# Start-up of the pipeline: tile 0's conditioned activations split over two PSUM banks, reordered first steps on the vector and tensor engines, longer PE warm-up

A Trainium2 kernel in raw Bass, reviewed for correctness before it was run.

## The reference

~~~python
import numpy as np
import jax
import jax.numpy as jnp
def _softmax(x, axis=-1):
    return jax.nn.softmax(x, axis=axis)
def _gelu(x):
    return jax.nn.gelu(x, approximate=True)
def _silu(x):
    return jax.nn.silu(x)
def _sigmoid(x):
    return jax.nn.sigmoid(x)
def _layernorm(x, axis=-1, eps=1e-05):
    m = jnp.mean(x, axis=axis, keepdims=True)
    v = jnp.var(x, axis=axis, keepdims=True)
    return (x - m) / jnp.sqrt(v + eps)
def _scatter_add(tgt, idx, src, axis=0):
    return tgt.at[idx].add(src)
def _segment_sum(src, seg, n):
    return jax.ops.segment_sum(src, seg, n)
kernel_name = 'mk_adaln_ffn_d1_seqx_r8_4db4c5'
def setup_inputs(seed: int=0):
    np.random.seed(seed)
    _w = jnp.asarray
    def _rec_inputs():
        import jax
        import jax.numpy as jnp
        _rk = jax.random.key(seed)
        x = -7.109e-05 + 0.9999 * jax.random.normal(jax.random.fold_in(_rk, 1), (64, 32, 512), jnp.float32)
        _lenS = 32 - jax.random.randint(jax.random.fold_in(_rk, 7), (64,), 0, max(1, 32 // 4) + 1, jnp.int32)
        _lenS2 = 32 - jax.random.randint(jax.random.fold_in(_rk, 8), (64,), 0, max(1, 32 // 4) + 1, jnp.int32)
        itok_B_0_15 = jax.random.randint(jax.random.fold_in(_rk, 11), (64,), 0, 16, jnp.int32)
        return (x, itok_B_0_15)
    x, itok_B_0_15 = _rec_inputs()
    def _L0_cond_setup():
        import jax, jax.numpy as jnp
        import numpy as np
        B, C, T = (64, 32, 512)
        S, D = (16, 32)
        key = jax.random.key(seed)
        k1, k2, k3 = jax.random.split(key, 3)
        x = jax.random.normal(k1, (B, C, T), dtype=jnp.float32)
        condition = jax.random.randint(k2, (B,), 0, S, dtype=jnp.int64)
        bound = float(np.sqrt(6.0 / C))
        weights = jax.random.uniform(k3, (S, C, D), dtype=jnp.float32, minval=-bound, maxval=bound)
        return {'x': x, 'condition': condition, 'weights': weights}
    _L0_cond_all = _L0_cond_setup()
    _L0_cond_in = {k: v for k, v in _L0_cond_all.items() if k in ('weights',)}
    del _L0_cond_all
    def _L0_ffn_setup():
        import jax, jax.numpy as jnp
        import numpy as np
        BATCH, TOK, DIM, OUT = (4, 256, 512, 512)
        E, R, TOP_K = (8, 16, 2)
        SCALING = 16.0 / R
        key = jax.random.key(seed)
        ks = jax.random.split(key, 6)
        return {'x': jax.random.normal(ks[0], (BATCH, TOK, DIM), dtype=jnp.float32), 'W_base': jax.random.normal(ks[1], (OUT, DIM), dtype=jnp.float32) / np.sqrt(DIM), 'b_base': jax.random.normal(ks[2], (OUT,), dtype=jnp.float32) * 0.01, 'W_gate': jax.random.normal(ks[3], (E, DIM), dtype=jnp.float32) * 0.01, 'A': jax.random.normal(ks[4], (E, R, DIM), dtype=jnp.float32) / np.sqrt(DIM), 'B': jax.random.normal(ks[5], (OUT, OUT // OUT * R * 0 + R), dtype=jnp.float32)[None].repeat(E, 0) * 0.0 + jax.random.normal(ks[5], (E, OUT, R), dtype=jnp.float32) * 0.02}
    _L0_ffn_all = _L0_ffn_setup()
    _L0_ffn_in = {k: v for k, v in _L0_ffn_all.items() if k in ('W_base', 'b_base', 'W_gate', 'A', 'B')}
    del _L0_ffn_all
    return {'x': x, 'itok_B_0_15': itok_B_0_15, 'L0_cond_weights': _L0_cond_in['weights'], 'L0_ffn_W_base': _L0_ffn_in['W_base'], 'L0_ffn_b_base': _L0_ffn_in['b_base'], 'L0_ffn_W_gate': _L0_ffn_in['W_gate'], 'L0_ffn_A': _L0_ffn_in['A'], 'L0_ffn_B': _L0_ffn_in['B']}
def reference(x, itok_B_0_15, L0_cond_weights, L0_ffn_W_base, L0_ffn_b_base, L0_ffn_W_gate, L0_ffn_A, L0_ffn_B):
    import jax
    import jax.numpy as jnp
    def _L0_cond_ref(x, condition, weights):
        import jax, jax.numpy as jnp
        import numpy as np
        B, C, T = (64, 32, 512)
        S, D = (16, 32)
        W = weights[condition]
        return jnp.einsum('bct,bcd->bdt', x, W)
    def _L0_ffn_ref(x, W_base, b_base, W_gate, A, B):
        import jax, jax.numpy as jnp
        import numpy as np
        BATCH, TOK, DIM, OUT = (4, 256, 512, 512)
        E, R, TOP_K = (8, 16, 2)
        SCALING = 16.0 / R
        result = jnp.einsum('bnd,od->bno', x, W_base) + b_base
        logits = jnp.einsum('bnd,ed->bne', x, W_gate)
        probs = jax.nn.softmax(logits.astype(jnp.float32), axis=-1)
        top_p, top_i = jax.lax.top_k(probs, TOP_K)
        top_p = top_p / jnp.sum(top_p, axis=-1, keepdims=True)
        top_p = top_p.astype(x.dtype)
        route_w = jnp.sum(jax.nn.one_hot(top_i, E, dtype=x.dtype) * top_p[..., None], axis=-2)
        h = jnp.einsum('bnd,erd->bner', x, A)
        hw = h * route_w[..., None]
        delta = jnp.einsum('bner,eor->bno', hw, B)
        return result + delta * SCALING
    x = x + _L0_ffn_ref(_L0_cond_ref(x, itok_B_0_15, L0_cond_weights), L0_ffn_W_base, L0_ffn_b_base, L0_ffn_W_gate, L0_ffn_A, L0_ffn_B)
    return x
_drawn_inputs = setup_inputs
def setup_inputs(seed=0):
    import zlib
    import numpy as np
    out = dict(_drawn_inputs(seed))
    spreads = {}
    factors = {'L0_ffn_b_base': 8.0}
    for name, (base, spread) in spreads.items():
        noise = np.random.default_rng([zlib.crc32(name.encode()), seed]).standard_normal(out[name].shape)
        drawn = base * np.exp(spread * noise) if base else spread * noise
        out[name] = jnp.asarray(drawn.astype(out[name].dtype))
    for name, factor in factors.items():
        out[name] = (out[name] * factor).astype(out[name].dtype)
    return out
~~~

## The kernel before

This version passed the check below.

~~~python
import concourse.bass as bass
from concourse import mybir
from contextlib import ExitStack
def adaln_ffn_kernel(
    nc: bass.Bass,
    x: bass.AP,
    cond: bass.AP,
    cond_w: bass.AP,
    w_all: bass.AP,
    b_lora: bass.AP,
    bias: bass.AP,
    out: bass.AP,
):
    f32 = mybir.dt.float32
    f32r = mybir.dt.float32r
    i32 = mybir.dt.int32
    u32 = mybir.dt.uint32
    ALU = mybir.AluOpType
    ACT = mybir.ActivationFunctionType
    P = 128
    BATCHES, C, D = x.shape
    Q = P // C
    TILES = BATCHES // Q
    CHUNKS = D // P
    RANKS = b_lora.shape[0]
    E = w_all.shape[1] - D - RANKS
    R = RANKS // E
    OUT = D
    BASE, H, G = OUT // 2, RANKS // 2, E // 2
    HALF = BASE + H
    ALL = 2 * HALF + E
    SIDE = H + E
    PAIRS = TILES // 2
    LAST = TILES - 1
    STEPS = 3 * CHUNKS
    TURN_AT, LORA_AT = 4, 9
    WARM_UP = 9
    x_tiles = x.rearrange("(t q) c n -> t (q c) n", q=Q)
    out_tiles = out.rearrange("(t q) c n -> t (q c) n", q=Q)
    w_chunks = w_all.rearrange("(c p) n -> c p n", p=P)
    ctx = ExitStack()
    with ctx:
        def sb(name, shape, dt=f32):
            return ctx.enter_context(nc.sbuf_tensor(name, shape, dt))
        def ps(name):
            return ctx.enter_context(nc.psum_tensor(name, [P, 512], f32))
        def sem(name):
            return ctx.enter_context(nc.semaphore(name))
        x_in = [sb(f"x_in{i}", [P, D]) for i in range(2)]
        xb_all = sb("xb_all", [P, TILES * D])
        w_raw = sb("w_raw", [P, CHUNKS, ALL])
        w_hi = sb("w_hi", [P, CHUNKS, ALL], f32r)
        w_lo = sb("w_lo", [P, CHUNKS, ALL], f32r)
        b_raw = sb("b_raw", [P, OUT])
        b_hi = sb("b_hi", [P, OUT], f32r)
        b_lo = sb("b_lo", [P, OUT], f32r)
        bias_sb = sb("bias_sb", [P, OUT])
        warm = sb("warm", [P, 512], mybir.dt.bfloat16)
        ident = sb("ident", [P, P])
        diag_mask = sb("diag_mask", [P, Q, C])
        channel = sb("channel", [P, 1], i32)
        expert_ids = sb("expert_ids", [P, E])
        cond_sb = sb("cond_sb", [P, TILES], i32)
        row_ids = sb("row_ids", [P, TILES], i32)
        row_now = [sb(f"row_now{i}", [P, 1], i32) for i in range(2)]
        mixw = [sb(f"mixw{i}", [P, C]) for i in range(2)]
        mix = [sb(f"mix{i}", [P, Q, C]) for i in range(2)]
        y_hi = [sb(f"y_hi{i}", [P, D], f32r) for i in range(2)]
        y_lo = [sb(f"y_lo{i}", [P, D], f32r) for i in range(2)]
        hw = [sb(f"hw{i}", [P, RANKS]) for i in range(2)]
        hwT_hi = [sb(f"hwT_hi{i}", [P, P], f32r) for i in range(2)]
        hwT_lo = [sb(f"hwT_lo{i}", [P, P], f32r) for i in range(2)]
        top = sb("top", [P, 8])
        top_ids = sb("top_ids", [P, 8], u32)
        one_hot = sb("one_hot", [P, 2, E])
        second = sb("second", [P, 1])
        total = sb("total", [P, 1])
        weight = sb("weight", [P, 1])
        route = sb("route", [P, E])
        y_ps = [ps(f"y_ps{i}") for i in range(2)]
        main_ps = [ctx.enter_context(nc.psum_tensor(f"main_ps{i}", [P, 2, 512], f32)) for i in range(2)]
        hwT_ps = [ps(f"hwT_ps{i}") for i in range(2)]
        x_landed = [sem(f"x_landed{i}") for i in range(2)]
        cond_landed = sem("cond_landed")
        w_landed = [sem(f"w_landed{c}") for c in range(CHUNKS)]
        b_landed = sem("b_landed")
        bias_landed = sem("bias_landed")
        mixw_landed = [sem(f"mixw_landed{i}") for i in range(2)]
        warm_ready = sem("warm_ready")
        channel_ready = sem("channel_ready")
        cleared = sem("cleared")
        mask_ready = sem("mask_ready")
        experts_ready = sem("experts_ready")
        ident_ready = sem("ident_ready")
        rows_ready = sem("rows_ready")
        row_staged = sem("row_staged")
        mix_ready = sem("mix_ready")
        xb_ready = sem("xb_ready")
        w_hi_ready = sem("w_hi_ready")
        w_lo_ready = sem("w_lo_ready")
        b_hi_ready = sem("b_hi_ready")
        b_lo_ready = sem("b_lo_ready")
        y_done = sem("y_done")
        y_hi_ready = sem("y_hi_ready")
        y_lo_ready = sem("y_lo_ready")
        main_done = sem("main_done")
        top_ready = sem("top_ready")
        ids_ready = sem("ids_ready")
        one_hot_ready = sem("one_hot_ready")
        second_ready = sem("second_ready")
        total_ready = sem("total_ready")
        weight_ready = sem("weight_ready")
        hw_ready = sem("hw_ready")
        hwT_done = sem("hwT_done")
        hwT_hi_ready = sem("hwT_hi_ready")
        hwT_lo_ready = sem("hwT_lo_ready")
        base_done = sem("base_done")
        result_ready = sem("result_ready")
        stored = sem("stored")
        def cols(buf, t):
            return buf[:, bass.ds(t * D, D)]
        def over_tiles(eng, step):
            for slot in range(2):
                step(slot, slot, 0)
            with eng.Fori(1, PAIRS - 1) as pair:
                for slot in range(2):
                    step(pair * 2 + slot, slot, pair)
            for slot in range(2):
                step(TILES - 2 + slot, slot, PAIRS - 1)
        def known(t):
            return isinstance(t, int)
        def held(eng, value):
            return value if known(value) else eng.to_reg(value)
        def at_least(t, n):
            return t >= n if known(t) else True
        def exists(t, ahead):
            return t + ahead < TILES if known(t) else True
        block = ctx.enter_context(nc.Block())
        @block.sync
        def _(sp):
            def load_x(t, slot, pair):
                if at_least(t, 2):
                    sp.wait_ge(y_done, t - 1)
                    sp.wait_ge(xb_ready, t - 1)
                sp.dma_start(x_in[slot][:, :], x_tiles[t, :, :]).then_inc(x_landed[slot], 16)
            def load_w(c):
                sp.dma_start(w_raw[:, c, :], w_chunks[c, :, :]).then_inc(w_landed[c], 16)
            def store(t, slot, pair):
                sp.wait_ge(result_ready, t + 1)
                sp.dma_start(out_tiles[t, :, :], cols(xb_all, t)).then_inc(stored, 16)
            sp.dma_start(cond_sb[:, :], cond).then_inc(cond_landed, 16)
            load_x(0, 0, 0)
            load_w(0)
            sp.wait_ge(rows_ready, 1)
            load_w(1)
            load_x(1, 1, 0)
            load_w(2)
            load_w(3)
            sp.dma_start(b_raw[:, :], b_lora).then_inc(b_landed, 16)
            sp.dma_start(bias_sb[:, :], bias.to_broadcast([P, OUT])).then_inc(bias_landed, 16)
            LEAD = 4
            for t in range(2, LEAD):
                load_x(t, t % 2, t // 2)
            with sp.Fori(0, (TILES - LEAD) // 2) as pair:
                for slot in range(2):
                    load_x(pair * 2 + LEAD + slot, slot, pair + LEAD // 2)
                    store(pair * 2 + slot, slot, pair)
            for t in range(TILES - LEAD, LAST):
                store(t, t % 2, t // 2)
            for half in range(2):
                n = slice(half * BASE, (half + 1) * BASE)
                sp.wait_ge(result_ready, LAST + half + 1)
                sp.dma_start(out_tiles[LAST, :, n], cols(xb_all, LAST)[:, n]).then_inc(stored, 16)
            sp.wait_ge(stored, 16 * (TILES + 1))
        @block.gpsimd
        def _(pool):
            for q in range(Q):
                last = pool.iota(channel[q * C:(q + 1) * C, :], [[0, 1]], base=0, channel_multiplier=1)
            last.then_inc(channel_ready, 1)
            def gather(t, slot):
                if known(t):
                    ids = row_ids[:, t:t + 1]
                    if t >= 2:
                        pool.wait_ge(mix_ready, t - 1)
                else:
                    ids = row_now[slot][:, :]
                    count = held(pool, t - 3)
                    pool.wait_ge(mix_ready, t - 1)
                    pool.tensor_copy(ids, row_ids[:, bass.ds(t, 1)]).then_inc(row_staged, 1)
                    pool.wait_ge(rows_ready, 1)
                    pool.wait_ge(row_staged, count)
                pool.indirect_dma_start(mixw[slot][:, :], None, cond_w,
                                        bass.IndirectOffsetOnAxis(ids, 0))\
                    .then_inc(mixw_landed[slot], 16)
            pool.wait_ge(rows_ready, 1)
            gather(0, 0)
            gather(1, 1)
            pool.memset(diag_mask[:, :, :], 0.0).then_inc(cleared, 1)
            pool.memset(ident[:, :], 0.0).then_inc(cleared, 1)
            pool.wait_ge(cleared, 2)
            for q in range(Q):
                last = pool.memset(diag_mask[q * C:(q + 1) * C, q, :], 1.0)
            last.then_inc(mask_ready, 1)
            pool.wait_ge(mask_ready, 1)
            pool.affine_select(out=ident[:, :], in_=ident[:, :], compare_op=ALU.not_equal, fill=1.0,
                               base=0, pattern=[[-1, P]], channel_multiplier=1).then_inc(ident_ready, 1)
            pool.wait_ge(ident_ready, 1)
            pool.iota(expert_ids[:, :], [[1, E]], base=0, channel_multiplier=0,
                      allow_small_or_imprecise_dtypes=True).then_inc(experts_ready, 1)
            def prepare(t, slot, pair):
                if exists(t, 2):
                    gather(t + 2, slot)
                if not at_least(t, 1):
                    pool.wait_ge(bias_landed, 16)
                pool.wait_ge(x_landed[slot], pair * 16 + 16)
                pool.tensor_tensor(cols(xb_all, t), x_in[slot][:, :], bias_sb[:, :], ALU.add)\
                    .then_inc(xb_ready, 1)
            over_tiles(pool, prepare)
        @block.scalar
        def _(act):
            def split_w(c):
                act.wait_ge(w_landed[c], 16)
                act.activation(w_hi[:, c, :], w_raw[:, c, :], ACT.Copy).then_inc(w_hi_ready, 1)
            def split_y(t, slot):
                act.wait_ge(y_done, t + 1)
                if at_least(t, 2):
                    act.wait_ge(main_done, t - 1)
                act.activation(y_hi[slot][:, :], y_ps[slot][:, :], ACT.Copy).then_inc(y_hi_ready, 1)
            def exp_second(t):
                act.wait_ge(top_ready, t + 1)
                act.activation(second[:, :], top[:, 0:1], ACT.Exp, bias=top[:, 1:2], scale=-1.0)\
                    .then_inc(second_ready, 1)
            def split_hwT(t, slot):
                act.wait_ge(hwT_done, t + 1)
                if at_least(t, 2):
                    act.wait_ge(base_done, t - 1)
                act.activation(hwT_hi[slot][:, :], hwT_ps[slot][:, 0:P], ACT.Copy)\
                    .then_inc(hwT_hi_ready, 1)
            split_w(0)
            split_w(1)
            split_y(0, 0)
            split_w(2)
            split_w(3)
            act.wait_ge(b_landed, 16)
            act.activation(b_hi[:, :], b_raw[:, :], ACT.Copy).then_inc(b_hi_ready, 1)
            def step(t, slot, pair):
                if at_least(t, 1):
                    exp_second(t - 1)
                if exists(t, 1):
                    split_y(t + 1, 1 - slot)
                if at_least(t, 1):
                    split_hwT(t - 1, 1 - slot)
            over_tiles(act, step)
            exp_second(TILES - 1)
            split_hwT(TILES - 1, 1)
        @block.vector
        def _(dve):
            dve.memset(warm[:, :], 0.0).then_inc(warm_ready, 1)
            dve.wait_ge(cond_landed, 16)
            dve.wait_ge(channel_ready, 1)
            dve.scalar_tensor_tensor(out=row_ids[:, :], in0=cond_sb[:, :], scalar=float(C),
                                     in1=channel[:, 0:1].to_broadcast([P, TILES]),
                                     op0=ALU.mult, op1=ALU.add).then_inc(rows_ready, 1)
            def select(t, slot, pair):
                dve.wait_ge(mixw_landed[slot], pair * 16 + 16)
                dve.tensor_tensor(mix[slot][:, :, :], mixw[slot][:, :].unsqueeze(1).to_broadcast([P, Q, C]),
                                  diag_mask[:, :, :], ALU.mult).then_inc(mix_ready, 1)
            def low_w(c):
                dve.wait_ge(w_hi_ready, c + 1)
                dve.tensor_tensor(w_lo[:, c, :], w_raw[:, c, :], w_hi[:, c, :].bitcast(f32),
                                  ALU.subtract).then_inc(w_lo_ready, 1)
            def low_y(t, slot):
                dve.wait_ge(y_hi_ready, t + 1)
                dve.tensor_tensor(y_lo[slot][:, :], y_ps[slot][:, :], y_hi[slot][:, :].bitcast(f32),
                                  ALU.subtract).then_inc(y_lo_ready, 1)
            def route_tile(t, slot, h=None, logits=None):
                if h is None:
                    h, logits = main_ps[slot][:, :, BASE:HALF], main_ps[slot][:, 1, HALF:HALF + E]
                count = held(dve, t + 1)
                dve.wait_ge(experts_ready, 1)
                dve.wait_ge(main_done, count)
                dve.max(top[:, :], logits).then_inc(top_ready, 1)
                dve.wait_ge(experts_ready, 1)
                dve.wait_ge(top_ready, count)
                dve.max_index(top_ids[:, :], top[:, :], logits).then_inc(ids_ready, 1)
                dve.wait_ge(ids_ready, t + 1)
                dve.tensor_tensor(one_hot[:, :, :],
                                  expert_ids[:, :].unsqueeze(1).to_broadcast([P, 2, E]),
                                  top_ids[:, 0:2].unsqueeze(2).to_broadcast([P, 2, E]),
                                  ALU.is_equal).then_inc(one_hot_ready, 1)
                dve.wait_ge(second_ready, t + 1)
                dve.tensor_scalar(total[:, :], second[:, :], 1.0, None, ALU.add).then_inc(total_ready, 1)
                dve.wait_ge(one_hot_ready, t + 1)
                if at_least(t, 1):
                    dve.wait_ge(hw_ready, t)
                dve.scalar_tensor_tensor(out=route[:, :], in0=one_hot[:, 1, :], scalar=second[:, 0:1],
                                         in1=one_hot[:, 0, :], op0=ALU.mult, op1=ALU.add)
                dve.wait_ge(total_ready, t + 1)
                dve.reciprocal(weight[:, :], total[:, :]).then_inc(weight_ready, 1)
                dve.wait_ge(weight_ready, t + 1)
                dve.scalar_tensor_tensor(
                    out=hw[slot][:, :].rearrange("p (h e r) -> p h e r", h=2, e=G),
                    in0=h.rearrange("p h (e r) -> p h e r", e=G),
                    scalar=weight[:, 0:1],
                    in1=route[:, :].rearrange("p (h e) -> p h e", h=2).unsqueeze(3).to_broadcast([P, 2, G, R]),
                    op0=ALU.mult, op1=ALU.mult).then_inc(hw_ready, 1)
            def low_hwT(t, slot):
                dve.wait_ge(hwT_hi_ready, t + 1)
                dve.tensor_tensor(hwT_lo[slot][:, :], hwT_ps[slot][:, 0:P], hwT_hi[slot][:, :].bitcast(f32),
                                  ALU.subtract).then_inc(hwT_lo_ready, 1)
            def finish(t, slot):
                dve.wait_ge(base_done, t + 1)
                dve.wait_ge(xb_ready, t + 1)
                tile = cols(xb_all, t).rearrange("p (h n) -> p h n", h=2)
                dve.tensor_tensor(tile, main_ps[slot][:, :, 0:BASE], tile, ALU.add)\
                    .then_inc(result_ready, 1)
            dve.wait_ge(mask_ready, 1)
            select(0, 0, 0)
            low_w(0)
            select(1, 1, 0)
            low_w(1)
            low_y(0, 0)
            low_w(2)
            low_w(3)
            dve.wait_ge(b_hi_ready, 1)
            dve.tensor_tensor(b_lo[:, :], b_raw[:, :], b_hi[:, :].bitcast(f32), ALU.subtract)\
                .then_inc(b_lo_ready, 1)
            dve.wait_ge(experts_ready, 1)
            def step(t, slot, pair):
                if at_least(t, 1):
                    route_tile(t - 1, 1 - slot)
                if exists(t, 2):
                    select(t + 2, slot, pair + 1)
                if at_least(t, 1):
                    low_hwT(t - 1, 1 - slot)
                if exists(t, 1):
                    low_y(t + 1, 1 - slot)
                if known(t) and t == LAST:
                    side = y_ps[0][:, 0:2 * SIDE].rearrange("p (h n) -> p h n", h=2)
                    route_tile(LAST, 1, side[:, :, 0:H], side[:, 1, H:SIDE])
                if at_least(t, 1):
                    finish(t - 1, 1 - slot)
            over_tiles(dve, step)
            low_hwT(LAST, 1)
            dve.wait_ge(xb_ready, TILES)
            for half in range(2):
                n = slice(half * BASE, (half + 1) * BASE)
                dve.wait_ge(base_done, LAST + half + 1)
                dve.tensor_tensor(cols(xb_all, LAST)[:, n], main_ps[1][:, half, 0:BASE],
                                  cols(xb_all, LAST)[:, n], ALU.add).then_inc(result_ready, 1)
        @block.tensor
        def _(pe):
            def mix_tile(t, slot, pair):
                pe.wait_ge(mix_ready, t + 1)
                pe.wait_ge(x_landed[slot], pair * 16 + 16)
                if at_least(t, 2):
                    pe.wait_ge(y_lo_ready, t - 1)
                for c in range(CHUNKS):
                    f = slice(c * P, (c + 1) * P)
                    last = pe.matmul(y_ps[slot][:, f], x_in[slot][:, f], mix[slot][:, :, :],
                                     start=True, stop=True)
                last.then_inc(y_done, 1)
            def operands(n, c, slot):
                y, w = ((y_hi, w_hi), (y_hi, w_lo), (y_lo, w_hi))[n]
                return y[slot][:, c * P:(c + 1) * P], w[:, c, :]
            def side_columns(w):
                first = w[:, BASE:BASE + SIDE]
                return bass.AP(first.tensor, first.offset, [first.ap[0], [HALF, 2], [1, SIDE]])
            def main(t, slot, passes):
                for i in passes:
                    c, n = divmod(i, 3)
                    if not at_least(t, 1) and n == 0:
                        pe.wait_ge(w_lo_ready, c + 1)
                    y, w = operands(n, c, slot)
                    for half in range(2):
                        n_cols = HALF + half * E
                        last = pe.matmul(main_ps[slot][:, half, 0:n_cols], y,
                                         w[:, half * HALF:half * HALF + n_cols],
                                         start=i == 0, stop=i == STEPS - 1)
                if i == STEPS - 1:
                    last.then_inc(main_done, 1)
            def turn(t, slot):
                pe.wait_ge(hw_ready, t + 1)
                if at_least(t, 2):
                    pe.wait_ge(hwT_lo_ready, t - 1)
                pe.transpose(hwT_ps[slot][:, 0:P], hw[slot][:, :], ident[:, :]).then_inc(hwT_done, 1)
            def lora(t, slot, by_half=False):
                pe.wait_ge(hwT_lo_ready, t + 1)
                parts = ((hwT_hi, b_hi), (hwT_hi, b_lo), (hwT_lo, b_hi))
                order = [(n, half) for n in range(3) for half in range(2)]
                if by_half:
                    order.sort(key=lambda x: x[1])
                for n, half in order:
                    h, w = parts[n]
                    last = pe.matmul(main_ps[slot][:, half, 0:BASE], h[slot][:, :],
                                     w[:, half * BASE:(half + 1) * BASE],
                                     start=False, stop=n == 2, skip_group_check=True)
                    if (n, half) == order[-1] or by_half and n == 2:
                        last.then_inc(base_done, 1)
            pe.wait_ge(warm_ready, 1)
            for _ in range(WARM_UP):
                pe.matmul(hwT_ps[1][:, :], warm[:, 0:P], warm[:, :], start=True, stop=True)
            mix_tile(0, 0, 0)
            pe.wait_ge(ident_ready, 1)
            def begin(t, slot, pair):
                if exists(t, 1):
                    mix_tile(t + 1, 1 - slot, pair + slot)
                pe.wait_ge(y_lo_ready, t + 1)
                if at_least(t, 2):
                    pe.wait_ge(result_ready, t - 1)
            def step(t, slot, pair):
                if known(t) and t == LAST:
                    return
                begin(t, slot, pair)
                main(t, slot, range(0, TURN_AT))
                if at_least(t, 1):
                    turn(t - 1, 1 - slot)
                main(t, slot, range(TURN_AT, LORA_AT))
                if at_least(t, 1):
                    if not at_least(t, 2):
                        pe.wait_ge(b_lo_ready, 1)
                    lora(t - 1, 1 - slot)
                main(t, slot, range(LORA_AT, STEPS))
            over_tiles(pe, step)
            begin(LAST, 1, PAIRS - 1)
            side = y_ps[0][:, 0:2 * SIDE].rearrange("p (h n) -> p h n", h=2)
            for i in range(STEPS):
                y, w = operands(i % 3, i // 3, 1)
                last = pe.matmul(side, y, side_columns(w), start=i == 0, stop=i == STEPS - 1)
            last.then_inc(main_done, 1)
            turn(LAST - 1, 0)
            for i in range(STEPS):
                y, w = operands(i % 3, i // 3, 1)
                for half in range(2):
                    pe.matmul(main_ps[1][:, half, 0:BASE], y, w[:, half * HALF:half * HALF + BASE],
                              start=i == 0, stop=i == STEPS - 1)
                if i == STEPS // 2 - 1:
                    lora(LAST - 1, 0)
                    turn(LAST, 1)
            lora(LAST, 1, by_half=True)
def kernel(**inputs):
    import numpy as np
    import concourse.bacc as bacc
    from concourse import mybir as mb
    from concourse.bass_utils import run_bass_kernel_spmd as run
    batches, channels, features = inputs["x"].shape
    quarter = 128 // channels
    ranks = inputs["L0_ffn_A"].shape[0] * inputs["L0_ffn_A"].shape[1]
    half_out, half_e = features // 2, inputs["L0_ffn_A"].shape[0] // 2
    base, gate = np.asarray(inputs["L0_ffn_W_base"]), np.asarray(inputs["L0_ffn_W_gate"])
    down, up = np.asarray(inputs["L0_ffn_A"]), np.asarray(inputs["L0_ffn_B"])
    columns = []
    for h in range(2):
        experts = slice(h * half_e, (h + 1) * half_e)
        columns += [base[h * half_out:(h + 1) * half_out], down[experts].reshape(-1, features)]
    arrays = {
        "x": inputs["x"],
        "cond": np.repeat(np.asarray(inputs["itok_B_0_15"]).reshape(-1, quarter).T, channels, axis=0),
        "cond_w": inputs["L0_cond_weights"].reshape(-1, channels),
        "w_all": np.concatenate(columns + [gate], axis=0).T,
        "b_lora": up.transpose(0, 2, 1).reshape(ranks, -1),
        "bias": inputs["L0_ffn_b_base"].reshape(1, -1),
    }
    arrays = {name: np.ascontiguousarray(a) for name, a in arrays.items()}
    nc = bacc.Bacc("TRN2", target_bir_lowering=False, num_devices=1)
    args = [nc.dram_tensor(name, a.shape, mb.dt.from_np(a.dtype), kind="ExternalInput").ap()
            for name, a in arrays.items()]
    out = nc.dram_tensor("out", (batches, channels, features), mb.dt.float32, kind="ExternalOutput").ap()
    adaln_ffn_kernel(nc, *args, out)
    r = run(nc, [arrays], core_ids=[0])
    return r.results[0]["out"]
~~~

## The change

The change shortens the prologue before the first main matmul. Tile 0's mixed activations are produced in two halves, one in `y_ps[0]` and one in the still idle `hwT_ps[0]`. ScalarE and VectorE can then split the first half into high and low parts while TensorE computes the second, and the main product starts on chunks 0 and 1 early. The mix of tile 1 moves into the middle of tile 0's main product, VectorE's opening work is reordered to match, and the warm-up is doubled to keep the PE clock up until real work arrives.

~~~diff
--- before.py
+++ after.py
@@ -33,9 +33,9 @@
     PAIRS = TILES // 2
     LAST = TILES - 1
     STEPS = 3 * CHUNKS
     TURN_AT, LORA_AT = 4, 9
-    WARM_UP = 9
+    WARM_UP = 18
     x_tiles = x.rearrange("(t q) c n -> t (q c) n", q=Q)
     out_tiles = out.rearrange("(t q) c n -> t (q c) n", q=Q)
     w_chunks = w_all.rearrange("(c p) n -> c p n", p=P)
     ctx = ExitStack()
@@ -99,8 +99,11 @@
         w_hi_ready = sem("w_hi_ready")
         w_lo_ready = sem("w_lo_ready")
         b_hi_ready = sem("b_hi_ready")
         b_lo_ready = sem("b_lo_ready")
+        first_y_done = sem("first_y_done")
+        first_y_hi_ready = sem("first_y_hi_ready")
+        first_y_lo_ready = sem("first_y_lo_ready")
         y_done = sem("y_done")
         y_hi_ready = sem("y_hi_ready")
         y_lo_ready = sem("y_lo_ready")
         main_done = sem("main_done")
@@ -134,8 +137,12 @@
         def at_least(t, n):
             return t >= n if known(t) else True
         def exists(t, ahead):
             return t + ahead < TILES if known(t) else True
+        def first_halves():
+            for h, bank in enumerate((y_ps[0], hwT_ps[0])):
+                f = slice(h * D // 2, (h + 1) * D // 2)
+                yield bank[:, 0:D // 2], y_hi[0][:, f], y_lo[0][:, f]
         block = ctx.enter_context(nc.Block())
         @block.sync
         def _(sp):
             def load_x(t, slot, pair):
@@ -237,9 +244,12 @@
                 act.activation(hwT_hi[slot][:, :], hwT_ps[slot][:, 0:P], ACT.Copy)\
                     .then_inc(hwT_hi_ready, 1)
             split_w(0)
             split_w(1)
-            split_y(0, 0)
+            for (y, hi, _), done, ready in zip(first_halves(), (first_y_done, y_done),
+                                               (first_y_hi_ready, y_hi_ready)):
+                act.wait_ge(done, 1)
+                act.activation(hi, y, ACT.Copy).then_inc(ready, 1)
             split_w(2)
             split_w(3)
             act.wait_ge(b_landed, 16)
             act.activation(b_hi[:, :], b_raw[:, :], ACT.Copy).then_inc(b_hi_ready, 1)
@@ -313,14 +323,17 @@
                 dve.wait_ge(xb_ready, t + 1)
                 tile = cols(xb_all, t).rearrange("p (h n) -> p h n", h=2)
                 dve.tensor_tensor(tile, main_ps[slot][:, :, 0:BASE], tile, ALU.add)\
                     .then_inc(result_ready, 1)
+            low_w(0)
             dve.wait_ge(mask_ready, 1)
             select(0, 0, 0)
-            low_w(0)
+            low_w(1)
+            for (y, hi, lo), have, ready in zip(first_halves(), (first_y_hi_ready, y_hi_ready),
+                                                (first_y_lo_ready, y_lo_ready)):
+                dve.wait_ge(have, 1)
+                dve.tensor_tensor(lo, y, hi.bitcast(f32), ALU.subtract).then_inc(ready, 1)
             select(1, 1, 0)
-            low_w(1)
-            low_y(0, 0)
             low_w(2)
             low_w(3)
             dve.wait_ge(b_hi_ready, 1)
             dve.tensor_tensor(b_lo[:, :], b_raw[:, :], b_hi[:, :].bitcast(f32), ALU.subtract)\
@@ -356,10 +369,14 @@
                 if at_least(t, 2):
                     pe.wait_ge(y_lo_ready, t - 1)
                 for c in range(CHUNKS):
                     f = slice(c * P, (c + 1) * P)
-                    last = pe.matmul(y_ps[slot][:, f], x_in[slot][:, f], mix[slot][:, :, :],
-                                     start=True, stop=True)
+                    dst = y_ps[slot][:, f]
+                    if not at_least(t, 1) and c >= CHUNKS // 2:
+                        dst = hwT_ps[0][:, (c - CHUNKS // 2) * P:(c - CHUNKS // 2 + 1) * P]
+                    last = pe.matmul(dst, x_in[slot][:, f], mix[slot][:, :, :], start=True, stop=True)
+                    if not at_least(t, 1) and c == CHUNKS // 2 - 1:
+                        last.then_inc(first_y_done, 1)
                 last.then_inc(y_done, 1)
             def operands(n, c, slot):
                 y, w = ((y_hi, w_hi), (y_hi, w_lo), (y_lo, w_hi))[n]
                 return y[slot][:, c * P:(c + 1) * P], w[:, c, :]
@@ -370,8 +387,10 @@
                 for i in passes:
                     c, n = divmod(i, 3)
                     if not at_least(t, 1) and n == 0:
                         pe.wait_ge(w_lo_ready, c + 1)
+                        if c == CHUNKS // 2:
+                            pe.wait_ge(y_lo_ready, 1)
                     y, w = operands(n, c, slot)
                     for half in range(2):
                         n_cols = HALF + half * E
                         last = pe.matmul(main_ps[slot][:, half, 0:n_cols], y,
@@ -402,8 +421,11 @@
                 pe.matmul(hwT_ps[1][:, :], warm[:, 0:P], warm[:, :], start=True, stop=True)
             mix_tile(0, 0, 0)
             pe.wait_ge(ident_ready, 1)
             def begin(t, slot, pair):
+                if not at_least(t, 1):
+                    pe.wait_ge(first_y_lo_ready, 1)
+                    return
                 if exists(t, 1):
                     mix_tile(t + 1, 1 - slot, pair + slot)
                 pe.wait_ge(y_lo_ready, t + 1)
                 if at_least(t, 2):
@@ -414,8 +436,10 @@
                 begin(t, slot, pair)
                 main(t, slot, range(0, TURN_AT))
                 if at_least(t, 1):
                     turn(t - 1, 1 - slot)
+                else:
+                    mix_tile(1, 1, 0)
                 main(t, slot, range(TURN_AT, LORA_AT))
                 if at_least(t, 1):
                     if not at_least(t, 2):
                         pe.wait_ge(b_lo_ready, 1)
~~~

## The check

The check is the build for the chip, then a run in the instruction-level simulator with its race detector on. The run must end, and the outputs must be finite and agree with the reference within bounds. The ways it can end:

A. it passes
B. a data race: two accesses to the same memory (SBUF, PSUM or DRAM) that nothing orders, a PSUM bank conflict among them
C. a semaphore race: a wait that different increments can meet, or an increment or clear that is not ordered with a wait and can change what the wait sees
D. deadlock or hang: instructions wait on each other for ever, whether the build finds the cycle, the simulator stops, or the run times out
E. NaN or inf turns up in an output or on the way
F. wrong values: finite, but they differ from the reference by more than the check allows
G. a read of memory that was never written or still holds another tile's data, or an access out of bounds
H. the build refuses the kernel: no space, an operand or instruction that the hardware rules do not allow, or a check of the builder such as low-precision accumulation
I. the chip stops the program with an error

## The review, before the run

Sizes: TILES=16, CHUNKS=4, D=512, BASE=256, STEPS=12. PSUM is 2 (`y_ps`) + 4 (`main_ps`) + 2 (`hwT_ps`) = 8 banks, as before. Three semaphores are added.

**`hwT_ps[0]` in its new role (highest risk).**
- Chunks 2 and 3 of tile 0 go to columns 0:128 and 128:256. ScalarE reads them after `y_done` ≥ 1, and VectorE after `y_hi_ready` ≥ 1.
- The next writer is `turn(0, 0)` in PE step 1, whose own guard on `hwT_lo_ready` applies only from t=2. PE has by then executed `pe.wait_ge(y_lo_ready, 1)` at i=6 of `main(0)`, so both readers are finished.
- Warm-up uses `hwT_ps[1]`, another bank.

**`y_ps[0]`.**
- Chunks 0 and 1 complete before `first_y_done`. PE then moves to a different bank, so ScalarE's read does not meet a PE write.
- VectorE reads `y_ps[0]` only after ScalarE's read signalled `first_y_hi_ready`. At that time ScalarE is on `hwT_ps[0]`, so the two are never in one bank together.
- The next writer is `mix_tile(2)`, behind `first_y_lo_ready` and `y_lo_ready` ≥ 1. Columns 256:512 stay unwritten for tile 0 and nothing reads them before tile 2 writes them.

**`y_hi[0]` and `y_lo[0]`.**
- `first_halves` gives slices 0:256 and 256:512, matching chunks 0–1 and 2–3 in `operands`.
- `main(0, range(0, 4))` reads chunks 0 and 1 only, behind `first_y_lo_ready`. That covers the high half transitively.
- i=4 and 5 are still chunk 1. i=6 is c=2, n=0, exactly where the added wait stands.
- `split_y(2)` overwrites `y_hi[0]` after `main_done` ≥ 1; `low_y(2)` follows it.

**`mix` and `x_in`.**
- `select(2)` overwrites `mix[0]`. VectorE has passed `y_hi_ready` ≥ 1, which follows `y_done` ≥ 1, and that increment sits on chunk 3, the last reader.
- `load_x(2)` waits for that same `y_done`.
- `mix_tile(1, 1, 0)` has the same arguments as before. Since `at_least(1, 1)` holds, it writes all four chunks to `y_ps[1]`.

**Counts.**
- `y_done`, `y_hi_ready` and `y_lo_ready` still rise once per tile: tile 0's second half supplies the first increment. The `t + 1` waits therefore keep their meaning.
- Each `first_*` semaphore has one increment and one wait.
- In the `Fori` bodies `at_least` returns True, so none of the special cases is emitted there.

**Deadlock.**
- VectorE runs `low_w(0)`, `select(0)`, `low_w(1)`, half 0, half 1, `select(1)`, `low_w(2)`, `low_w(3)`.
- ScalarE runs `split_w(0)`, `split_w(1)`, half 0, half 1, `split_w(2)`, `split_w(3)`.
- PE runs mix 0, i=0..3 (needs `w_lo_ready` ≥ 2, already produced before half 0), mix 1 (needs `select(1)`), then i=6 (needs `w_lo_ready` ≥ 3).
- `select(1)` needs only its gather. `low_w(2)` needs ScalarE past half 1, which needs only mix 0.
- `low_y(1)` waits for mix 1, which PE reaches without anything later from VectorE.
- SP's early wait on `rows_ready` is met before `low_w(0)`. Moving `low_w(0)` ahead of the mask wait closes no cycle, because Pool waits for `mix_ready` only after setting `mask_ready`.

**Accumulation.** `mix_tile(1)` interrupts the open group in `main_ps[0]` but writes `y_ps[1]`. By the Trainium skill's PSUM page, a first matmul clears written-bits only in its own bank and quadrants, so the partial sums survive. Each mix matmul is a complete group.

**Operands and numerics.** Each subtract has one PSUM input, every operand starts at partition 0, and `bitcast` on sliced access patterns was already used for `w_hi`. The arithmetic per element is unchanged. Warm-up results are never read.

The place deserving least trust is the borrowed `hwT_ps[0]` bank, since `turn(0)` carries no explicit guard for it; the i=6 wait closes it.

A 93%, B 2.5%, C 1%, D 1.5%, E 0.3%, F 0.7%, G 0.4%, H 0.5%, I 0.1%.

Forecast: A.

## The result

The version passed the check.

## Which parts matter

Each of these was run through the same check:

- the change without its part at lines 241 to 241 (from `split_y(0, 0)`) of the kernel before: read memory that it had not written, or went out of bounds ("RuntimeError: Attempt to read data for psum tensor y_ps0 (id: 1) accessed memory that's partially uninitialized")
- the change without its part at lines 317 to 361 (from `dve.wait_ge(mask_ready, 1)`) of the kernel before: deadlocked ("DeadlockException: Deadlock detected! / simulate(): machine quiescent with 16 timeline(s) still parked — deadlock: /   core 0 I-245: parked on SemWait { wait: SyncWait { sync_type: semaphore, id: 125, ant_name: Some("first_y_done"), wait_mode: sem_ge_imm, wait_value: Some(1), wait_reg: None }, receive_overhead_ns: 8 }")

## Why

The change holds because it moves tile 0 through three engines in two halves, and every half has a producer, a bank and a signal of its own.

**First half, `y_ps[0]` columns 0:256.** PE writes chunks 0 and 1 and signals with `last.then_inc(first_y_done, 1)`. ScalarE waits for that, copies, and raises `first_y_hi_ready`. VectorE waits for it, subtracts, and raises `first_y_lo_ready`, and PE takes that in `begin` through `pe.wait_ge(first_y_lo_ready, 1)`. The first four steps of `main(0)` use chunks 0 and 1 only, since `divmod(i, 3)` gives c=0 for i=0..2 and c=1 for i=3. Nothing else orders this half before i=0: the `w_lo_ready` waits there are met by `low_w(0)` and `low_w(1)`, which stand before the halves in VectorE's code. Without the wait in `begin`, PE could read `y_hi[0]` while it is being written (not run).

**Second half, `hwT_ps[0]` columns 0:256.** PE fills it while ScalarE may be reading `y_ps[0]`, so the two engines are in different banks. Had both halves stayed in `y_ps[0]`, the early read could have met PE's write in one bank (not run).

The next writer of `hwT_ps[0]` is `turn(0, 0)`, whose `hwT_lo_ready` guard is skipped for tile 0. Before it, PE passes `pe.wait_ge(y_lo_ready, 1)` at i=6, and in `begin` for tile 1 it waits for `y_lo_ready` ≥ 2. Both follow VectorE's last read of that bank, which itself follows ScalarE's.

**The i=6 wait.** On VectorE, `select(1, 1, 0)` and `low_w(2)` stand after both halves. PE's `mix_tile(1)` waits for the first through `mix_ready` ≥ 2, and i=6 waits for the second through `w_lo_ready` ≥ 3. If in-order completion on VectorE counts, the wait repeats an order that already exists. No run with it left out is shown, so the evidence does not settle whether it is needed.

**Unwritten columns.** For tile 0, `y_ps[0]` columns 256:512 are never written. The run that kept `split_y(0, 0)` shows this: its copy takes `y_ps[slot][:, :]`, all 512 columns, and stopped with "Attempt to read data for psum tensor y_ps0 (id: 1) accessed memory that's partially uninitialized". The full-width copy on ScalarE thus had to go with the new placement.

**Signals.** The second run put back VectorE's opening order and `mix_tile` as they were. In ScalarE's code `act.wait_ge(done, 1)` for `first_y_done` stands after `split_w(1)`. The only increment of that semaphore is in the new `mix_tile`, so with the old one no increment ever comes. The message names a wait on `first_y_done` at 1. That run reverts two engines' parts at once, so it does not test the VectorE reorder alone.

**Counts.** `y_done`, `y_hi_ready` and `y_lo_ready` still rise once for tile 0, on its second half. Had both halves raised `y_done`, `split_y(1)`, which waits for 2, could have run before `mix_tile(1)` (not run).

**Accumulation.** `mix_tile(1)` runs inside the open group of `main_ps[0]` but writes `y_ps[1]`. The Trainium skill's page "PSUM — Partial Sum Buffer" limits a first matmul's clearing to its own bank and quadrants, so the partial sums stay.

The doubled `WARM_UP` writes only `hwT_ps[1]` with `start=True, stop=True`, and its result is never read. Whether it or the earlier start saves time is not shown.

## On a chip

The pass says nothing of the gain: the Trainium skill's page "TensorE: Matmul & The Clock Gate" describes a free-running activity window of about 3.4 µs, so how much 18 warm-up matmuls help on a chip, and whether the PE stays warm until `mix_tile(0)`, is open. That the engines keep out of each other's bank in the prologue rests on the placement in two banks and on the semaphores in the code; no chip run is shown.

## The review in hindsight

The forecast of A was right. The risk it ranked highest was the borrowed bank, which it followed to its next writer: `turn(0, 0)` skips its `hwT_lo_ready` guard for tile 0, and the review found that PE had already passed a wait behind both readers. Its count that "tile 0's second half supplies the first increment" settled the later `t + 1` waits.

The two runs with parts left out agree with its reading. It noted that columns 256:512 of `y_ps[0]` stay unwritten and that nothing reads them, and the retained `split_y(0, 0)` failed on that very read. It gave each `first_*` semaphore one increment and one wait, and removing the one increment of `first_y_done` left ScalarE parked.

It names the i=6 wait as closing the `hwT_ps[0]` question, and that wait does. The wait in `begin` for tile 1 on `y_lo_ready` ≥ 2 also stands before `turn(0, 0)`, so the bank was guarded more than once.

## What to carry to other kernels

When a first trip is split into halves or moved to a borrowed buffer, check that every reader of the old buffer was narrowed: a full-width read left behind reaches memory nobody writes, as the first run with a part left out shows. For each new semaphore that has one increment and one wait, find that increment and confirm it is emitted, since a missing one parked a whole kernel here. For a borrowed PSUM bank, follow it to its next regular writer, and see which wait stands behind the last borrowed read when that writer's own guard is skipped on early trips.
